# A change to a kernel

A Trainium2 kernel in Tile. Each change is traced through the code before it is run; then its result is given, and at the end why.

## The kernel

This version passes the check below. Parts that the changes do not touch are left out, as marked.

~~~python
# ... lines 1 to 5 stand in the diff
from concourse.masks import make_identity
from concourse._compat import with_exitstack
F32 = mybir.dt.float32
U32 = mybir.dt.uint32
I32 = mybir.dt.int32
BF16 = mybir.dt.bfloat16
AF = mybir.ActivationFunctionType
ALU = mybir.AluOpType
AX = mybir.AxisListType
P = 128
HEADS = 8
CHUNK = 64
KNN = 30
EPS = 1e-5
TINY = 1e-20
NEG = -1e9
# ... lines 22 to 27 stand in the diff
    x_d, ctx_d, mask_d = aps["x"], aps["ctx_4096"], aps["mask_Bx1x4096_ff1"]
    B, C, T = x_d.shape
    assert C == P and T == 1024
    NJ = T // P
    NH = T // 512
    NCH = T // CHUNK
    E = NJ * KNN
    SL = 32
    DH = C // HEADS
    const = ctx.enter_context(tc.tile_pool(name="const", bufs=1))
    dram = ctx.enter_context(tc.tile_pool(name="dram", bufs=1, space=bass.MemoryType.DRAM))
    ident = const.tile([P, P], F32, tag="ident", name="ident")
    make_identity(nc, ident)
    identb = const.tile([P, P], BF16, tag="identb", name="identb")
    nc.vector.tensor_copy(identb, ident)
    hmask = const.tile([P, HEADS], F32, tag="hmask", name="hmask")
    nc.gpsimd.memset(hmask, 1.0)
    nc.gpsimd.affine_select(
        out=hmask, in_=hmask, compare_op=ALU.is_ge, fill=0.0, base=0,
        pattern=[[-DH, HEADS]], channel_multiplier=1,
    )
    nc.gpsimd.affine_select(
        out=hmask, in_=hmask, compare_op=ALU.is_ge, fill=0.0, base=DH - 1,
        pattern=[[DH, HEADS]], channel_multiplier=-1,
    )
    neghalf = const.tile([P, 3], F32, tag="neghalf", name="neghalf")
    nc.vector.memset(neghalf, -0.5)
    avg = const.tile([P, P], F32, tag="avg", name="avg")
    nc.vector.memset(avg, 1.0 / P)
    ones3 = const.tile([P, P], BF16, tag="ones3", name="ones3")
# ... lines 58 to 60 left out
    left = NEG
    for _ in range(3):
        m, e = math.frexp(left)
        piece = math.ldexp(round(m * 256.0), e - 8)
        pieces.append(piece)
        left -= piece
    assert left == 0.0
    neg3 = const.tile([P, 1], F32, tag="neg3", name="neg3")
    nc.gpsimd.memset(neg3, pieces[2])
    for i in (1, 0):
        nc.gpsimd.affine_select(
            out=neg3, in_=neg3, compare_op=ALU.is_ge, fill=pieces[i], base=-1 - i,
            pattern=[[0, 1]], channel_multiplier=1,
        )
    pi = const.tile([P, 4], I32, tag="pi", name="pi")
# ... lines 76 to 78 left out
    pf = const.tile([P, 8], F32, tag="pf", name="pf")
    nc.vector.tensor_copy(pf[:, 0:3], pi[:, 0:3])
    pcol, lo_p, n4c = pf[:, 0:1], pf[:, 3:4], pf[:, 4:5]
    nc.vector.tensor_scalar(pf[:, 5:6], pf[:, 2:3], 24.0, None, ALU.is_lt)
    nc.vector.tensor_scalar_add(lo_p, pf[:, 1:2], 1.0)
    nc.vector.tensor_mul(lo_p, lo_p, pf[:, 5:6])
    nc.vector.tensor_scalar_add(lo_p, lo_p, -1.0)
    nc.vector.tensor_sub(n4c, pcol, pf[:, 2:3])
    nc.vector.tensor_scalar_mul(n4c, n4c, 1.0 / 32.0)
# ... lines 88 to 95 stand in the diff
        out=sel, in_=sel, compare_op=ALU.is_ge, fill=0.0, base=0,
        pattern=[[-32, 4], [-8, 3]], channel_multiplier=1,
    )
    nc.gpsimd.affine_select(
        out=sel, in_=sel, compare_op=ALU.is_ge, fill=0.0, base=7,
        pattern=[[32, 4], [8, 3]], channel_multiplier=-1,
    )
    sel2 = sel.rearrange("p e c -> p (e c)")
    win = const.tile([P, 3 * C], F32, tag="win", name="win")
    nc.sync.dma_start(win, aps["W_inT"])
    wout = const.tile([P, C], F32, tag="wout", name="wout")
    nc.sync.dma_start(wout, aps["W_outT"])
    cols = const.tile([P, 5], F32, tag="cols", name="cols")
    b_in = aps["L0_xattn_b_in"]
    for i in range(3):
        nc.sync.dma_start(cols[:, i : i + 1], b_in[i * C : (i + 1) * C].unsqueeze(1))
    nc.sync.dma_start(cols[:, 3:4], aps["L0_xattn_b_out"].unsqueeze(1))
    nc.vector.tensor_scalar_mul(cols[:, 4:5], cols[:, 0:1], 1.0 / math.sqrt(DH))
    bk, bv, bo, bq = cols[:, 1:2], cols[:, 2:3], cols[:, 3:4], cols[:, 4:5]
    bkm = const.tile([P, HEADS], F32, tag="bkm", name="bkm")
    nc.vector.tensor_scalar(bkm, hmask, bk, None, ALU.mult)
    def spread(name, n):
        t = const.tile([P, n], F32, tag=name, name=name)
# ... lines 119 to 121 left out
        nc.sync.dma_start(t, w.partition_broadcast(P))
# ... lines 123 to 130 left out
    we = const.tile([P, 6, 3], F32, tag="we", name="we")
    nc.vector.tensor_add(we, w1[:, :, 0:3], w1[:, :, 3:6])
    nc.vector.tensor_add(we, we, wm.to_broadcast([P, 6, 3]))
    wef = we.rearrange("p j f -> p (j f)")
    def linear(dst, srcs, w, first):
        nc.scalar.mul(dst, srcs[0], w[:, first : first + 1])
        for i, s in enumerate(srcs[1:], 1):
            nc.vector.scalar_tensor_tensor(
                dst, s, w[:, first + i : first + i + 1], dst, ALU.mult, ALU.add
            )
    def root(pool, dst, v, shape, tag):
        rc = pool.tile(shape, F32, tag=f"{tag}_rc", name=f"{tag}_rc")
        nc.scalar.activation(dst, v, AF.Sqrt)
        nc.vector.reciprocal(rc, dst)
        nc.gpsimd.tensor_mul(rc, rc, v)
        nc.gpsimd.tensor_add(rc, rc, dst)
        nc.gpsimd.tensor_scalar(dst, rc, 0.5, None, ALU.mult)
    x1_d = [dram.tile([P, T], F32, tag=f"x1_{b}", name=f"x1_{b}") for b in range(B)]
    xt_d = [dram.tile([P, T], F32, tag=f"xt_{b}", name=f"xt_{b}") for b in range(B)]
    sph_d = [dram.tile([P, 3 * E], F32, tag=f"sph_{b}", name=f"sph_{b}") for b in range(B)]
    hl_d = [
        [dram.tile([2 * SL, P], BF16, tag=f"hl_{b}_{j}", name=f"hl_{b}_{j}") for j in range(NJ)]
        for b in range(B)
    ]
    nb_d = [
        dram.tile([4, 2 * SL, NJ, 32], BF16, tag=f"nb_{b}", name=f"nb_{b}") for b in range(B)
    ]
    st1 = const.tile([P, 6, B, 6], F32, tag="st1", name="st1")
    PAIRS = ((0, 1), (0, 2), (1, 2))
    with ExitStack() as part:
# ... lines 161 to 170 stand in the diff
            nc.gpsimd.memset(v, 0.0)
            vxs.append(v)
            for name, rows in (("mb3", mb3s), ("nx3", nx3s)):
# ... lines 174 to 221 stand in the diff
                for c in range(8):
                    t0 = (g * 8 + c) * CHUNK
                    for d in range(2):
                        nc.tensor.matmul(
                            ps[d * CHUNK : (d + 1) * CHUNK, c, :, :],
                            cx[:, t0 : t0 + CHUNK],
                            win[:, 2 * C : 3 * C].rearrange(
                                "p (a e f) -> p a e f", e=2, f=DH
                            )[:, :, d, :],
                            start=True,
                            stop=True,
                        )
                for d in range(2):
# ... lines 235 to 241 stand in the diff
            nc.tensor.matmul(ps, win[:, 0:C], cx[:, sl], start=True, stop=True)
            nc.scalar.activation(qT, ps, AF.Identity, bias=bq, scale=1.0 / math.sqrt(DH))
            kx = p2.tile([P, HEADS, 512], F32, tag="kx", name=f"kx_{b}_{h}")
            ps = ps_1.tile([P, 512], F32, tag="ps1", name=f"ps_k_{b}_{h}")
            nc.tensor.matmul(ps, win[:, C : 2 * C], cx[:, sl], start=True, stop=True)
            for i in range(HEADS):
                nc.scalar.activation(
                    kx[:, i, :], ps, AF.Identity,
                    bias=bkm[:, i : i + 1], scale=hmask[:, i : i + 1],
                )
            proj[b, h] = (qT, kx)
        def scores(s):
            b, h, pr = s // NJ, s % NJ // 4, s % 4
            qT, kx = proj[b, h]
            sc = ps_sc.tile([P, HEADS, CHUNK], F32, tag="sc", name=f"sc_{s}")
            for e in range(2):
                te = pr * P + e * CHUNK
                tg = h * 512 + te
                dst = sc[e * CHUNK : (e + 1) * CHUNK, :, :]
                nc.tensor.matmul(
                    dst, qT[:, te : te + CHUNK], kx[:, :, te : te + CHUNK],
                    start=True, stop=False,
                )
                nc.tensor.matmul(
                    dst,
                    ones3[:, 0:CHUNK],
                    mb3s[b % 2][:, tg : tg + CHUNK]
                    .unsqueeze(1)
                    .to_broadcast([P, HEADS, CHUNK]),
                    start=False,
                    stop=True,
                )
            pairs[s] = sc
        def exponents(s):
            sc = pairs[s]
            mx = p2.tile([P, HEADS], F32, tag="mx", name=f"mx_{s}")
            nc.vector.tensor_reduce(mx, sc, AX.X, ALU.max, negate=True)
            pr_t = p2.tile([P, HEADS, CHUNK], F32, tag="pr", name=f"pr_{s}")
            sm = p2.tile([P, HEADS, 1], F32, tag="sm", name=f"sm_{s}")
            for i in range(HEADS):
                nc.scalar.activation(
                    pr_t[:, i, :], sc[:, i, :], AF.Exp, bias=mx[:, i : i + 1],
# ... lines 284 to 306 stand in the diff
                        vxs[b % 2][:, ch, hp, :, :],
                        pts[:, hp, e * CHUNK : (e + 1) * CHUNK],
# ... lines 309 to 330 stand in the diff
        def norm1(b):
            mv = p2.tile([P, 2], F32, tag="lnmv", name=f"lnmv_{b}")
# ... lines 333 to 340 stand in the diff
            nc.vector.reciprocal(rc, sd)
            nc.gpsimd.tensor_mul(rc, rc, mv[:, 1:2])
# ... lines 343 to 355 stand in the diff
                for c in range(4):
                    t0 = (g * 4 + c) * P
                    nc.tensor.transpose(px[:, c, :], r[:, t0 : t0 + P], ident)
                nc.scalar.copy(xt[:, g * 512 : (g + 1) * 512], px.rearrange("p a b -> p (a b)"))
# ... lines 360 to 367 stand in the diff
                nc.tensor.matmul(
# ... lines 369 to 375 stand in the diff
        def eight(s, i):
            ds, top, idx = near[s]
            sl = slice(i * 8, (i + 1) * 8)
            nc.vector.max(top[:, sl], ds)
# ... lines 380 to 401 stand in the diff
            for e in range(4):
                nc.sync.dma_start(
                    lb[e * 32 : (e + 1) * 32, :],
                    d[SL + e * 8 : SL + (e + 1) * 8, :]
# ... lines 406 to 419 stand in the diff
                pg = ps_g.tile([P, 512], F32, tag="g", name=f"ps_g_{s}_{r}")
                for i in range(3):
                    for e in range(4):
                        nc.tensor.matmul(
                            pg[e * 32 : (e + 1) * 32, :],
                            tp[:, i, :],
                            oh[:, e * 1024 + r * 512 : e * 1024 + (r + 1) * 512],
                            start=(i == 0),
                            stop=(i == 2),
                        )
                pgs.append(pg)
            near[s] = (lb, pgs)
# ... lines 432 to 438 stand in the diff
                    lb[:, r * 512 : (r + 1) * 512], lo_p, pg, ALU.is_equal, ALU.mult,
                )
                for k in range(r * 4, r * 4 + 4):
                    nc.tensor.matmul(
                        pr.rearrange("p (e k) c -> p k e c", k=8)[:, k],
                        mk[:, k, :],
                        sel2,
# ... lines 446 to 483 stand in the diff
            G.tensor_scalar(sph[:, 0, :], rc[:, 0, :], 0.5, None, ALU.mult)
            G.tensor_scalar(ax[:, 0, :], rc[:, 1, :], 0.5, None, ALU.mult)
# ... lines 486 to 511 stand in the diff
            for i, (u, v) in enumerate(PAIRS):
                s = p1.tile([P, E], F32, tag=f"h_s{i}", name=f"h_s{i}_{b}")
                G.tensor_add(s, sph[:, u, :], sph[:, v, :])
                sums.append(s)
            yield
            for c in range(3):
                V.bn_stats(st1[:, c, b, :], sph[:, c, :])
            yield
# ... lines 520 to 593 stand in the diff
        nc.scalar.activation(
            dst, src, AF.Identity, bias=s[:, i : i + 1], scale=a[:, i : i + 1]
        )
        nc.vector.scalar_tensor_tensor(dst, dst, SLOPE, dst, ALU.mult, ALU.max)
    with ExitStack() as part:
        q1 = part.enter_context(tc.tile_pool(name="q1", bufs=1))
        q2 = part.enter_context(tc.tile_pool(name="q2", bufs=2))
        ps_q = part.enter_context(tc.tile_pool(name="ps_q", bufs=2, space=bass.MemoryType.PSUM))
        S = q1.tile([P, B, 3, E], F32, tag="S", name="S")
        for b in range(B):
            nc.sync.dma_start(S[:, b, :, :].rearrange("p c e -> p (c e)"), sph_d[b])
        def moments(layer, n, stats):
            name = f"bn{layer}"
            t = lambda tag, m: q1.tile([P, m], F32, tag=f"{name}{tag}", name=f"{name}{tag}")
            mv = q1.tile([P, n, 2], F32, tag=f"{name}mv", name=f"{name}mv")
            for i in range(n):
                nc.vector.bn_aggr(mv[:, i, :], stats[:, i, :, :])
            m, v, vs = t("m", n), t("v", n), t("vs", n)
            pm = ps_q.tile([P, n], F32, tag="psq", name=f"{name}pm")
            nc.vector.tensor_copy(v, mv[:, :, 0])
# ... lines 614 to 617 left out
            nc.vector.tensor_add(v, v, mv[:, :, 1])
# ... lines 619 to 622 left out
        def norm(layer, n, m, v):
# ... lines 624 to 628 left out
            sd = q1.tile([P, n], F32, tag=f"{name}sd", name=f"{name}sd")
# ... lines 630 to 682 left out
        a2, s2 = norm(1, 3, *moments(1, 3, st2))
# ... lines 684 to 694 left out
    r1 = ctx.enter_context(tc.tile_pool(name="r1", bufs=1))
    r2 = ctx.enter_context(tc.tile_pool(name="r2", bufs=2))
    r3 = ctx.enter_context(tc.tile_pool(name="r3", bufs=3))
    ps_s = ctx.enter_context(tc.tile_pool(name="ps_s", bufs=3, space=bass.MemoryType.PSUM))
# ... lines 699 to 714 left out
    def weights(b):
        hi = r2.tile([P, NJ, 32], BF16, tag="hi", name=f"hi_{b}")
        co = r2.tile([P, NJ, 32], BF16, tag="co", name=f"co_{b}")
        for a in range(4):
            rows = slice(a * 32, (a + 1) * 32)
# ... lines 720 to 725 left out
        m = r2.tile([P, NJ, 1], F32, tag="am", name=f"am_{b}")
# ... lines 727 to 733 left out
        at = r2.tile([P, NJ, 32], F32, tag="at", name=f"at_{b}")
# ... lines 735 to 743 left out
    built, held, sums = {}, {}, {}
    def build(t):
        b, j = t // NJ, t % NJ
        if j == 0:
            held[b] = weights(b)
        hi, co, ap = held[b]
        h32 = r3.tile([P, 1, 32, 32], BF16, tag="h32", name=f"h32_{t}")
        nc.scalar.copy(h32[:, 0], hi[:, j, :].unsqueeze(2).to_broadcast([P, 32, 32]))
        oh = r3.tile([P, 32, 4, 32], BF16, tag="oh", name=f"oh3_{t}")
        nc.vector.tensor_tensor(
            oh.rearrange("p g a i -> p a g i"),
            h32.to_broadcast([P, 4, 32, 32]),
            ihi.to_broadcast([P, 4, 32, 32]),
            ALU.is_equal,
        )
        yield
        eq = r2.tile([P, 32, 32], BF16, tag="eq", name=f"eq_{t}")
        nc.vector.tensor_tensor(
            eq, co[:, j : j + 1, :].to_broadcast([P, 32, 32]), ilo, ALU.is_equal
        )
        bm = r3.tile([P, 3, 32, 32], BF16, tag="bm", name=f"bm_{t}")
        for i in range(3):
            nc.vector.tensor_mul(
                bm[:, i], eq, ap[:, i, j : j + 1, :].to_broadcast([P, 32, 32])
            )
        built[t] = (oh, bm)
    def load1(b):
        xb = r2.tile([P, T], F32, tag="x1", name=f"x1r_{b}")
        nc.sync.dma_start(xb, x1_d[b])
# ... lines 773 to 798 stand in the diff
        nc.vector.tensor_add(xs, xs, acc.rearrange("p c g a -> p c a g"))
        if h == NH - 1:
            nc.sync.dma_start(out[b], xb)
    loaded = {0: load1(0)}
    NT = B * NJ
# ... lines 804 to 848 stand in the diff
    import concourse.tile as _tile
    from concourse import mybir as _mybir
    from concourse.bass_utils import run_bass_kernel_spmd as _run
    given = {k: _np.asarray(v) for k, v in inputs.items()}
    given["W_inT"] = given.pop("L0_xattn_W_in").T
    given["W_outT"] = given.pop("L0_xattn_W_out").T
    nc = _bacc.Bacc("TRN2", target_bir_lowering=False, num_devices=1)
    arrays, aps = {}, {}
    for name, a in given.items():
        a = _np.ascontiguousarray(a)
        arrays[f"in_{name}_dram"] = a
        aps[name] = nc.dram_tensor(
# ... lines 861 to 867 left out
~~~

## The check

Each version is built for the chip and then run in the instruction-level simulator with its race detector on. The run must end, and the outputs must be finite and agree with the reference within bounds. A version can fail by a data race, a semaphore race, a deadlock, NaN or inf, wrong values, a read of memory that it has not written, or a refusal by the build. The simulator fills memory that was never written with NaN and refuses most reads of bytes that still belong to an earlier tile. Tile gives a tile its slot at its first write; tiles of one tag take their slots in the order in which the code first writes them, while other ready work may be reordered; a deadlock over slots is found when the kernel is built.

## Change 1, to the kernel above

~~~diff
--- before.py
+++ after.py
@@ -1,5 +1,5 @@
 import math
-from contextlib import ExitStack
+from contextlib import ExitStack, contextmanager
 import concourse.bass as bass
 import concourse.tile as tile
 from concourse import mybir
@@ -22,6 +22,26 @@
 SLOPE = 0.2
 GONE = -3.0e38
 PI = math.pi
+@contextmanager
+def written_order(tc):
+    block = tc.nc.cur_bb
+    traced = block.bb.instructions
+    last = traced[-1]
+    yield
+    assert tc.nc.cur_bb is block
+    start = next(k for k in reversed(range(len(traced))) if traced[k] is last) + 1
+    before = {}
+    for i in traced[start:]:
+        if i.engine in before:
+            tc.add_manual_dep(
+                i,
+                before[i.engine].name,
+                mybir.DependencyInfo(
+                    mybir.DependencyClass.NoSync, mybir.DependencyReason.DATA
+                ),
+                reason="written order",
+            )
+        before[i.engine] = i
 @with_exitstack
 def kernel_body(ctx: ExitStack, tc: tile.TileContext, aps: dict, out: bass.AP):
     nc = tc.nc
@@ -88,8 +108,10 @@
     after0, after1 = pf[:, 6:7], pf[:, 7:8]
     nc.vector.tensor_scalar(after0, pcol, 1.0, None, ALU.is_ge)
     nc.vector.tensor_scalar(after1, pcol, 2.0, None, ALU.is_ge)
-    self2 = const.tile([P, 2], BF16, tag="self2", name="self2")
-    nc.vector.tensor_copy(self2, pcol.to_broadcast([P, 2]))
+    own2 = const.tile([P, NJ, 2, 2], BF16, tag="own2", name="own2")
+    nc.vector.tensor_copy(own2[:, :, 0, :], pcol.unsqueeze(2).to_broadcast([P, NJ, 2]))
+    for j in range(NJ):
+        nc.vector.memset(own2[:, j, 1, :], float(j))
     sel = const.tile([P, 4, 3], F32, tag="sel", name="sel")
     nc.gpsimd.memset(sel, 1.0)
     nc.gpsimd.affine_select(
@@ -161,10 +183,10 @@
         p1 = part.enter_context(tc.tile_pool(name="p1", bufs=1))
         p2 = part.enter_context(tc.tile_pool(name="p2", bufs=2))
         p3 = part.enter_context(tc.tile_pool(name="p3", bufs=3))
-        ps_pd = part.enter_context(tc.tile_pool(name="ps_pd", bufs=1, space=bass.MemoryType.PSUM))
+        ps_pd = part.enter_context(tc.tile_pool(name="ps_pd", bufs=2, space=bass.MemoryType.PSUM))
         ps_sc = part.enter_context(tc.tile_pool(name="ps_sc", bufs=1, space=bass.MemoryType.PSUM))
         ps_g = part.enter_context(tc.tile_pool(name="ps_g", bufs=2, space=bass.MemoryType.PSUM))
-        ps_1 = part.enter_context(tc.tile_pool(name="ps_1", bufs=3, space=bass.MemoryType.PSUM))
+        ps_1 = part.enter_context(tc.tile_pool(name="ps_1", bufs=2, space=bass.MemoryType.PSUM))
         vxs, mb3s, nx3s = [], [], []
         for i in range(2):
             v = p1.tile([P, NCH, 4, 2, DH], F32, tag=f"vx{i}", name=f"vx{i}")
@@ -174,48 +196,59 @@
                 m = p1.tile([P, T], BF16, tag=f"{name}{i}", name=f"{name}{i}")
                 nc.gpsimd.memset(m, 0.0)
                 rows.append(m)
-        def load(b):
-            cx = p2.tile([P, T], F32, tag="cx", name=f"cx_{b}", bufs=3)
+        def load_ctx(b):
+            cx = p2.tile([P, T], F32, tag="cx", name=f"cx_{b}")
             nc.sync.dma_start(cx, ctx_d[b])
+            per[b] = dict(cx=cx)
+        def load_rest(b):
             xb = p2.tile([P, T], F32, tag="xb", name=f"xb_{b}")
             nc.sync.dma_start(xb, x_d[b])
             mb = p2.tile([P, T], F32, tag="mb", name=f"mb_{b}")
             nc.sync.dma_start(mb, mask_d[b, 0].partition_broadcast(P))
-            return cx, xb, mb
-        def prepare(b, cx):
+            per[b].update(xb=xb, mb=mb)
+        def squares(b):
+            cx = per[b]["cx"]
             sq = p1.tile([P, T], F32, tag="sq", name=f"sq_{b}")
             nc.scalar.activation(sq, cx, AF.Square)
-            nx3 = nx3s[b % 2]
             nf = p1.tile([3, T], F32, tag="nf", name=f"nf_{b}")
-            nt = p1.tile([3, T], F32, tag="sq", name=f"nt_{b}")
             for h in range(NH):
                 sl = slice(h * 512, (h + 1) * 512)
                 pn = ps_1.tile([3, 512], F32, tag="ps1", name=f"ps_n_{b}_{h}")
                 nc.tensor.matmul(pn, neghalf, sq[:, sl], start=True, stop=True)
                 nc.scalar.copy(nf[:, sl], pn)
-            for after in (after0, after1):
-                nc.gpsimd.tensor_copy(nx3[0:3, :], nf)
-                nc.gpsimd.tensor_scalar(nt, nx3[0:3, :], after[0:3, :], None, ALU.mult)
-                nc.gpsimd.tensor_sub(nf, nf, nt)
-            nc.gpsimd.tensor_copy(nx3[0:3, :], nf)
             pc = ps_1.tile([P, NJ, 4], F32, tag="ps1", name=f"ps_c_{b}")
             for j in range(NJ):
                 nc.tensor.transpose(pc[:, j, 0:3], cx[0:3, j * P : (j + 1) * P], ident[0:3, 0:3])
             tf = p2.tile([P, 3, NJ], F32, tag="tf", name=f"tf_{b}")
             nc.scalar.copy(tf, pc[:, :, 0:3].rearrange("p j c -> p c j"))
+            per[b].update(nf=nf, tf=tf)
+        def split_squares(b, turn):
+            nx3, nf = nx3s[b % 2], per[b]["nf"]
+            if turn < 2:
+                after = (after0, after1)[turn]
+                nt = p1.tile([3, T], F32, tag="nt", name=f"nt_{b}_{turn}")
+                nc.gpsimd.tensor_copy(nx3[0:3, :], nf)
+                nc.gpsimd.tensor_scalar(nt, nx3[0:3, :], after[0:3, :], None, ALU.mult)
+                nc.gpsimd.tensor_sub(nf, nf, nt)
+            else:
+                nc.gpsimd.tensor_copy(nx3[0:3, :], nf)
+        def split_channels(b):
             tp = p2.tile([P, 3, 32], BF16, tag="tp", name=f"tp_{b}", bufs=3)
+            tf = per[b]["tf"]
             nc.gpsimd.memset(tp, 0.0)
             for i in range(3):
                 dst = tp[:, i, 0:24].rearrange("p (c j) -> p c j", c=3)
                 nc.gpsimd.tensor_copy(dst, tf)
                 if i < 2:
                     nc.gpsimd.tensor_sub(tf, tf, dst)
-            return nx3, tp
+            rel = p2.tile([P, 3, E], F32, tag="rel", name=f"rel_{b}")
+            per[b].update(tp=tp, rel=rel)
+        def mask_bias(b):
+            nc.gpsimd.tensor_scalar(
+                mb3s[b % 2][0:3, :], per[b]["mb"][0:3, :], 0.0, neg3[0:3, :], ALU.is_le, ALU.mult
+            )
         def values(b):
-            cx, xb, mb = per[b][0]
-            nc.gpsimd.tensor_scalar(
-                mb3s[b % 2][0:3, :], mb[0:3, :], 0.0, neg3[0:3, :], ALU.is_le, ALU.mult
-            )
+            cx = per[b]["cx"]
             vx = vxs[b % 2]
             for g in range(NCH // 8):
                 ps = ps_1.tile([P, 8, 4, DH], F32, tag="ps1", name=f"ps_v_{b}_{g}")
@@ -235,7 +268,7 @@
                     rows = slice(d * CHUNK, (d + 1) * CHUNK)
                     nc.scalar.copy(vx[rows, g * 8 : g * 8 + 8, :, d, :], ps[rows])
         def project(b, h):
-            cx = per[b][0][0]
+            cx = per[b]["cx"]
             sl = slice(h * 512, (h + 1) * 512)
             qT = p2.tile([P, 512], F32, tag="qT", name=f"qT_{b}_{h}")
             ps = ps_1.tile([P, 512], F32, tag="ps1", name=f"ps_q_{b}_{h}")
@@ -284,23 +317,29 @@
                     accum_out=sm[:, i, :],
                 )
             pairs[s] = (pr_t, sm)
-        def attend(s):
-            b, h, pr = s // NJ, s % NJ // 4, s % 4
-            pr_t, sm = pairs.pop(s)
+        def normalize(s):
+            pr_t, sm = pairs[s]
             nc.vector.reciprocal(sm, sm)
             nc.gpsimd.tensor_mul(pr_t, pr_t, sm.to_broadcast([P, HEADS, CHUNK]))
-            flat = pr_t.rearrange("p h k -> p (h k)")
+        def turned(s):
+            flat = pairs[s][0].rearrange("p h k -> p (h k)")
             pt = ps_1.tile([P, 4, P], F32, tag="ps1", name=f"ps_pt_{s}")
             for hp in range(4):
                 nc.tensor.transpose(pt[:, hp, :], flat[:, hp * P : (hp + 1) * P], ident)
+            pairs[s] = pt
+        def turned_copy(s):
             pts = p2.tile([P, 4, P], F32, tag="pts", name=f"pts_{s}")
-            nc.scalar.copy(pts, pt)
+            nc.scalar.copy(pts, pairs[s])
+            pairs[s] = pts
+        def attend(s):
+            b, h, pr = s // NJ, s % NJ // 4, s % 4
+            pts = pairs.pop(s)
             if pr == 0:
-                outs[b, h] = ps_1.tile([P, 512], F32, tag="ot", name=f"ps_ot_{b}_{h}", bufs=1)
-            ot = outs[b, h]
+                outs[b, h] = p2.tile([P, 512], F32, tag="ots", name=f"ots_{b}_{h}")
+            ot = ps_1.tile([P, P], F32, tag="ps1", name=f"ps_ot_{s}")
             for e in range(2):
                 ch = (h * 512 + pr * P) // CHUNK + e
-                o0 = pr * P + e * CHUNK
+                o0 = e * CHUNK
                 for hp in range(4):
                     nc.tensor.matmul(
                         ot[hp * 32 : (hp + 1) * 32, o0 : o0 + CHUNK],
@@ -309,22 +348,23 @@
                         start=True,
                         stop=True,
                     )
-            if pr == 3:
-                ots = p2.tile([P, 512], F32, tag="ots", name=f"ots_{b}_{h}", bufs=1)
-                nc.scalar.activation(ots, outs.pop((b, h)), AF.Identity, bias=bv)
-                y = ps_1.tile([P, 512], F32, tag="ps1", name=f"ps_y_{b}_{h}")
-                nc.tensor.matmul(y, wout, ots, start=True, stop=True)
-                outs[b, h] = y
+            nc.scalar.activation(
+                outs[b, h][:, pr * P : (pr + 1) * P], ot, AF.Identity, bias=bv
+            )
+        def attended(b, h):
+            y = ps_1.tile([P, 512], F32, tag="ps1", name=f"ps_y_{b}_{h}")
+            nc.tensor.matmul(y, wout, outs.pop((b, h)), start=True, stop=True)
+            ys = p2.tile([P, 512], F32, tag="ys", name=f"ys_{b}_{h}", bufs=1)
+            nc.scalar.activation(ys, y, AF.Identity, bias=bo)
+            outs[b, h] = ys
         def residual(b, h):
-            cx, xb, mb = per[b][0]
+            xb, mb = per[b]["xb"], per[b]["mb"]
             sl = slice(h * 512, (h + 1) * 512)
-            ym = p2.tile([P, 512], F32, tag="ym", name=f"ym_{b}_{h}", bufs=1)
-            nc.vector.scalar_tensor_tensor(
-                ym, outs.pop((b, h)), bo, mb[:, sl], ALU.add, ALU.mult
-            )
-            nc.gpsimd.tensor_add(xb[:, sl], xb[:, sl], ym)
+            ys = outs.pop((b, h))
+            nc.gpsimd.tensor_mul(ys, ys, mb[:, sl])
+            nc.gpsimd.tensor_add(xb[:, sl], xb[:, sl], ys)
         def moments1(b, h):
-            xb = per[b][0][1]
+            xb = per[b]["xb"]
             if h == 0:
                 norms[b] = p2.tile([P, NH, 6], F32, tag="lnst", name=f"lnst_{b}")
             nc.vector.bn_stats(norms[b][:, h, :], xb[:, h * 512 : (h + 1) * 512])
@@ -333,8 +373,10 @@
             nc.vector.bn_aggr(mv, norms[b])
             sd = p2.tile([P, 1], F32, tag="lnsd", name=f"lnsd_{b}")
             nc.gpsimd.tensor_scalar(mv[:, 1:2], mv[:, 1:2], EPS, None, ALU.add)
+            norms[b] = (mv, sd)
+        def norm_root(b):
+            mv, sd = norms[b]
             nc.scalar.activation(sd, mv[:, 1:2], AF.Sqrt)
-            norms[b] = (mv, sd)
         def norm2(b):
             mv, sd = norms[b]
             rc = p2.tile([P, 1], F32, tag="lnrc", name=f"lnrc_{b}")
@@ -343,13 +385,16 @@
             nc.gpsimd.tensor_add(rc, rc, sd)
             nc.gpsimd.tensor_scalar(sd, rc, 0.5, None, ALU.mult)
         def norm3(b):
+            mv, sd = norms[b]
+            nc.vector.reciprocal(sd, sd)
+            nc.gpsimd.tensor_scalar(mv[:, 0:1], mv[:, 0:1], sd, -1.0, ALU.mult, ALU.mult)
+        def norm4(b):
             mv, sd = norms.pop(b)
-            nc.vector.reciprocal(sd, sd)
-            r = per[b][0][1]
-            nc.gpsimd.tensor_scalar(r, r, mv[:, 0:1], sd, ALU.subtract, ALU.mult)
+            r = per[b]["xb"]
+            nc.scalar.activation(r, r, AF.Identity, bias=mv[:, 0:1], scale=sd)
             nc.sync.dma_start(x1_d[b], r)
         def transposed(b):
-            r = per[b][0][1]
+            r = per[b]["xb"]
             xt = p2.tile([P, T], F32, tag="xt", name=f"xt_{b}", bufs=1)
             for g in range(NJ // 4):
                 px = ps_1.tile([P, 4, C], F32, tag="ps1", name=f"ps_x_{b}_{g}")
@@ -360,8 +405,8 @@
             nc.sync.dma_start(xt_d[b], xt)
         def distances(s):
             b, j = s // NJ, s % NJ
-            cx, nx3 = per[b][0][0], per[b][1]
-            ds = p3.tile([P, T], F32, tag="ds", name=f"ds_{s}")
+            cx, nx3 = per[b]["cx"], nx3s[b % 2]
+            pds = []
             for h in range(NH):
                 pd = ps_pd.tile([P, 512], F32, tag="pd", name=f"pd_{s}_{h}")
                 sl = slice(h * 512, (h + 1) * 512)
@@ -369,7 +414,12 @@
                     pd, cx[:, j * P : (j + 1) * P], cx[:, sl], start=True, stop=False
                 )
                 nc.tensor.matmul(pd, ones3, nx3[:, sl], start=False, stop=True)
-                nc.scalar.copy(ds[:, sl], pd)
+                pds.append(pd)
+            near[s] = pds
+        def distances_copy(s):
+            ds = p3.tile([P, T], F32, tag="ds", name=f"ds_{s}")
+            for h, pd in enumerate(near[s]):
+                nc.scalar.copy(ds[:, h * 512 : (h + 1) * 512], pd)
             top = p3.tile([P, SL], F32, tag="top", name=f"top_{s}")
             idx = p3.tile([P, SL], U32, tag="idx", name=f"idx_{s}")
             near[s] = (ds, top, idx)
@@ -380,22 +430,29 @@
             nc.vector.max_index(idx[:, sl], top[:, sl], ds)
             if i < 3:
                 nc.vector.match_replace(ds, top[:, sl], ds, GONE)
-        def spread_indices(s):
-            b, j = s // NJ, s % NJ
+        def split_indices(s):
             idx = near[s][2]
             hu = ps_1.tile([P, 2, SL], U32, tag="ps1", name=f"hu_{s}")
             nc.vector.tensor_scalar(hu[:, 0, :], idx, P - 1, None, ALU.bitwise_and)
             nc.vector.tensor_scalar(hu[:, 1, :], idx, 7, None, ALU.logical_shift_right)
+            near[s] = hu
+        def turn_indices(s):
             hl = p3.tile([P, 2, SL], BF16, tag="hl", name=f"hl_{s}")
-            nc.scalar.copy(hl, hu)
-            nc.scalar.copy(hl[:, 0, KNN:SL], self2)
-            nc.gpsimd.memset(hl[:, 1, KNN:SL], float(j))
+            nc.scalar.copy(hl, near[s])
+            nc.scalar.copy(hl[:, :, KNN:SL], own2[:, s % NJ])
             pt = ps_1.tile([2 * SL, P], BF16, tag="ps1", name=f"ps_hl_{s}")
             nc.tensor.transpose(pt, hl.rearrange("p a s -> p (a s)"), identb)
+            near[s] = pt
+        def spread_indices(s):
+            b, j = s // NJ, s % NJ
             ht = p3.tile([2 * SL, P], BF16, tag="ht", name=f"ht_{s}")
-            nc.scalar.copy(ht, pt)
+            nc.scalar.copy(ht, near[s])
             d = hl_d[b][j]
             nc.sync.dma_start(d, ht)
+            nc.sync.dma_start(
+                nb_d[b].rearrange("a s j g -> s a j g")[:, :, j, :],
+                ht.rearrange("s (a g) -> s a g", a=4),
+            )
             hb = p2.tile([P, SL * P], BF16, tag="hb", name=f"hb_{s}", bufs=3)
             nc.sync.dma_start(hb, d[0:SL, :].rearrange("s n -> (s n)").partition_broadcast(P))
             lb = p3.tile([P, 8 * P], BF16, tag="lb", name=f"lb_{s}", bufs=2)
@@ -406,14 +463,10 @@
                     .rearrange("s n -> (s n)")
                     .partition_broadcast(32),
                 )
-            nc.sync.dma_start(
-                nb_d[b].rearrange("a s j g -> s a j g")[:, :, j, :],
-                ht.rearrange("s (a g) -> s a g", a=4),
-            )
             near[s] = (hb, lb)
         def onehot(s):
             oh, lb = near[s]
-            tp = per[s // NJ][2]
+            tp = per[s // NJ]["tp"]
             nc.vector.tensor_scalar(oh, oh, pcol, None, ALU.is_equal)
             pgs = []
             for r in range(2):
@@ -432,7 +485,7 @@
         def masked(s):
             lb, pgs = near[s]
             mk = p2.tile([P, 8, P], F32, tag="mk", name=f"mk_{s}")
-            pr = ps_1.tile([P, SL, 3], F32, tag="ps1", name=f"ps_r_{s}")
+            pr = ps_1.tile([P, SL, 3], F32, tag="psr", name=f"ps_r_{s}", bufs=1)
             for r, pg in enumerate(pgs):
                 nc.vector.scalar_tensor_tensor(
                     mk[:, r * 4 : r * 4 + 4, :].rearrange("p k n -> p (k n)"),
@@ -446,38 +499,44 @@
                         start=True,
                         stop=True,
                     )
-            own = p2.tile([P, 1, 3], F32, tag="own", name=f"own_{s}")
-            nc.scalar.copy(own, pr[:, KNN : KNN + 1, :])
-            near[s] = (pr, own)
+            near[s] = pr
+        def found(s):
+            got = p2.tile([P, SL, 3], F32, tag="got", name=f"got_{s}")
+            nc.scalar.copy(got, near[s])
+            near[s] = got
         def relative(s):
             b, j = s // NJ, s % NJ
-            pr, own = near.pop(s)
-            nc.vector.tensor_sub(
-                per[b][3][:, :, j * KNN : (j + 1) * KNN].rearrange("p c k -> p k c"),
-                pr[:, 0:KNN, :],
-                own.to_broadcast([P, KNN, 3]),
+            got = near.pop(s)
+            nc.gpsimd.tensor_sub(
+                per[b]["rel"][:, :, j * KNN : (j + 1) * KNN].rearrange("p c k -> p k c"),
+                got[:, 0:KNN, :],
+                got[:, KNN : KNN + 1, :].to_broadcast([P, KNN, 3]),
             )
         def features(b):
-            rel = per[b][3]
+            rel = per[b]["rel"]
             ft = lambda tag: p1.tile([P, 2, E], F32, tag=f"f_{tag}", name=f"f_{tag}_{b}")
             half = lambda tag: p1.tile([P, E], F32, tag=f"h_{tag}", name=f"h_{tag}_{b}")
             V, G = nc.vector, nc.gpsimd
             sph = p2.tile([P, 3, E], F32, tag="sph", name=f"sph_{b}")
             sqr = p1.tile([P, 3, E], F32, tag="f_sqr", name=f"f_sqr_{b}")
             nc.scalar.activation(sqr, rel, AF.Square)
+            ax, fy, ay = ft("ax"), ft("fy"), ft("ay")
+            nc.scalar.activation(ax[:, 1, :], rel[:, 0, :], AF.Abs)
+            nc.scalar.copy(fy[:, 0, :], rel[:, 2, :])
+            nc.scalar.copy(fy[:, 1, :], rel[:, 1, :])
+            nc.scalar.activation(ay, fy, AF.Abs)
             s2 = ft("s2")
             G.tensor_add(s2[:, 1, :], sqr[:, 0, :], sqr[:, 1, :])
             G.tensor_add(s2[:, 0, :], s2[:, 1, :], sqr[:, 2, :])
             vv, rr = ft("vv"), ft("rr")
             G.tensor_scalar(vv, s2, TINY, None, ALU.max)
+            yield
+            left = half("left")
             nc.scalar.activation(rr, vv, AF.Sqrt)
+            G.tensor_scalar(left, rel[:, 0, :], 0.0, None, ALU.is_lt)
+            G.tensor_scalar(s2, s2, TINY, None, ALU.is_ge)
+            yield
             rc = ft("sw")
-            ax, fy, ay = ft("ax"), ft("fy"), ft("ay")
-            nc.scalar.activation(ax[:, 1, :], rel[:, 0, :], AF.Abs)
-            nc.scalar.copy(fy[:, 0, :], rel[:, 2, :])
-            nc.scalar.copy(fy[:, 1, :], rel[:, 1, :])
-            nc.scalar.activation(ay, fy, AF.Abs)
-            yield
             V.reciprocal(rc, rr)
             G.tensor_mul(rc, rc, vv)
             G.tensor_add(rc, rc, rr)
@@ -486,26 +545,27 @@
             yield
             big, t, swap = ft("vv"), ft("rr"), ft("sw")
             V.scalar_tensor_tensor(big, ay, 1e-30, ax, ALU.max, ALU.max)
+            V.reciprocal(big, big)
             V.tensor_tensor(t, ay, ax, ALU.min)
-            yield
-            V.reciprocal(big, big)
             G.tensor_mul(t, t, big)
-            nc.scalar.activation(t, t, AF.Arctan)
             G.tensor_sub(swap, ay, ax)
             G.tensor_scalar(swap, swap, 0.0, None, ALU.is_gt)
+            G.tensor_scalar(fy, fy, 0.0, 2.0, ALU.is_ge, ALU.mult)
+            yield
+            nc.scalar.activation(t, t, AF.Arctan)
+            G.tensor_scalar(fy, fy, -1.0, None, ALU.add)
+            yield
             turn = ft("ax")
             G.tensor_scalar(turn, t, -2.0, PI / 2, ALU.mult, ALU.add)
             G.tensor_mul(turn, turn, swap)
             G.tensor_add(t, t, turn)
-            left, back = half("left"), half("back")
-            G.tensor_scalar(left, rel[:, 0, :], 0.0, None, ALU.is_lt)
+            yield
+            back = half("back")
             G.tensor_scalar(back, t[:, 1, :], -2.0, PI, ALU.mult, ALU.add)
             G.tensor_mul(back, back, left)
             G.tensor_add(t[:, 1, :], t[:, 1, :], back)
-            G.tensor_scalar(fy, fy, 0.0, 2.0, ALU.is_ge, ALU.mult)
-            G.tensor_scalar(fy, fy, -1.0, None, ALU.add)
             G.tensor_mul(t, t, fy)
-            G.tensor_scalar(s2, s2, TINY, None, ALU.is_ge)
+            yield
             G.tensor_mul(sph[:, 1:3, :], t, s2)
             nc.sync.dma_start(sph_d[b], sph.rearrange("p c e -> p (c e)"))
             sums = []
@@ -520,74 +580,97 @@
             for i, s in enumerate(sums):
                 V.bn_stats(st1[:, 3 + i, b, :], s)
         per, proj, pairs, outs, norms, near, feats = {}, {}, {}, {}, {}, {}, {}
-        def begin(b):
-            loaded = load(b)
-            nx3, tp = prepare(b, loaded[0])
-            rel = p2.tile([P, 3, E], F32, tag="rel", name=f"rel_{b}")
-            per[b] = (loaded, nx3, tp, rel)
         extras = {}
-        def plan(step, place, f, *args):
-            extras.setdefault((step, place), []).append((f, args))
+        def plan(step, f, *args):
+            extras.setdefault(step, []).append((f, args))
         def turn(b):
+            if b not in feats:
+                feats[b] = features(b)
             next(feats[b], None)
-        def start_features(b):
-            feats[b] = features(b)
-            next(feats[b])
         S = B * NJ
         for b in range(B):
             t0 = b * NJ
             if b > 0:
-                plan(t0 - 4, 0, begin, b)
-                plan(t0 - 3, 4, values, b)
-                plan(t0 - 2, 4, project, b, 0)
-            plan(t0 + 2, 4, project, b, 1)
+                plan(t0 - 6, load_ctx, b)
+                plan(t0 - 4, load_rest, b)
+                plan(t0 - 5, squares, b)
+                plan(t0 - 4, split_squares, b, 0)
+                plan(t0 - 3, split_squares, b, 1)
+                plan(t0 - 2, split_squares, b, 2)
+                plan(t0 - 2, split_channels, b)
+                plan(t0 - 2, mask_bias, b)
+                plan(t0 - 3, values, b)
+                plan(t0 - 2, project, b, 0)
+            plan(t0 + 2, project, b, 1)
             for h in range(NH):
                 done = t0 + 4 * h + 4
-                plan(done, 2, residual, b, h)
-                plan(done, 4, moments1, b, h)
-            plan(t0 + 9, 2, norm1, b)
-            plan(t0 + 10, 0, norm2, b)
-            plan(t0 + 10, 4, norm3, b)
-            plan(t0 + 11, 3, transposed, b)
-            plan(t0 + 9, 4, start_features, b)
-            for step, place in ((11, 2), (12, 2), (12, 3), (14, 2), (15, 2)):
-                plan(t0 + step, place, turn, b)
-        begin(0)
-        values(0)
-        project(0, 0)
-        scores(0)
-        distances(0)
-        for s in range(S + NJ + 1):
-            def extra(place):
-                for f, args in extras.pop((s, place), []):
-                    f(*args)
-            extra(0)
-            if s < S:
+                plan(done, attended, b, h)
+                plan(done + 1, residual, b, h)
+                plan(done + 2, moments1, b, h)
+            plan(t0 + 10, norm1, b)
+            plan(t0 + 11, norm_root, b)
+            plan(t0 + 12, norm2, b)
+            plan(t0 + 13, norm3, b)
+            plan(t0 + 13, norm4, b)
+            plan(t0 + 14, transposed, b)
+            for i in range(10):
+                plan(t0 + 11 + i, turn, b)
+        def step(s):
+            now = 0 <= s < S
+            past = lambda lag: 0 <= s - lag < S
+            if now:
                 exponents(s)
-            if 2 <= s < S + 2:
+            if past(1):
+                turn_indices(s - 1)
+            if now:
+                eight(s, 0)
+            if s + 1 < S:
+                distances(s + 1)
+            if past(1):
+                spread_indices(s - 1)
+                turned(s - 1)
+            if s + 1 < S:
+                distances_copy(s + 1)
+            if past(1):
+                turned_copy(s - 1)
+            if past(3):
+                found(s - 3)
+            if past(2):
                 onehot(s - 2)
-            if s < S:
-                eight(s, 0)
-            extra(1)
-            if 2 <= s < S + 2:
+            if past(1):
+                attend(s - 1)
+            if now:
+                eight(s, 1)
+            if s + 1 < S and s >= 0:
+                scores(s + 1)
+            if past(2):
                 masked(s - 2)
-            if s < S:
-                eight(s, 1)
-            extra(2)
-            if s < S:
-                attend(s)
-                if s + 1 < S:
-                    distances(s + 1)
+            if now:
+                normalize(s)
                 eight(s, 2)
-            extra(3)
-            if 2 <= s < S + 2:
-                relative(s - 2)
-            if s + 1 < S:
-                scores(s + 1)
-            if s < S:
+            if past(3):
+                relative(s - 3)
+            for f, args in extras.pop(s, []):
+                f(*args)
+            if now:
                 eight(s, 3)
-                spread_indices(s)
-            extra(4)
+                split_indices(s)
+        with written_order(tc):
+            load_ctx(0)
+            load_rest(0)
+            squares(0)
+            for i in range(3):
+                split_squares(0, i)
+            split_channels(0)
+            mask_bias(0)
+            values(0)
+            project(0, 0)
+            scores(0)
+            distances(0)
+            distances_copy(0)
+            for s in range(S + 21 - NJ):
+                step(s)
+            assert not extras, extras.keys()
     epool = ctx.enter_context(tc.tile_pool(name="epool", bufs=1))
     Z = epool.tile([P, B, E], F32, tag="Z", name="Z")
     def lrelu(dst, src, a, s, i):
@@ -773,26 +856,28 @@
         xt = r2.tile([P, NJ, C], F32, tag="xt", name=f"xtr_{b}")
         nc.sync.dma_start(xt.rearrange("p j c -> p (j c)"), xt_d[b])
         xh = r2.tile([P, 3, NJ, C], BF16, tag="xh", name=f"xh_{b}")
-        xr = r1.tile([P, NJ, C], F32, tag="xr", name=f"xr_{b}")
-        nc.scalar.copy(xh[:, 0], xt)
-        nc.gpsimd.tensor_sub(xr, xt, xh[:, 0])
-        nc.scalar.copy(xh[:, 1], xr)
-        nc.gpsimd.tensor_sub(xr, xr, xh[:, 1])
-        nc.scalar.copy(xh[:, 2], xr)
-        return xb, xt, xh
+        for i in range(3):
+            nc.scalar.copy(xh[:, i], xt)
+            if i < 2:
+                nc.gpsimd.tensor_sub(xt, xt, xh[:, i])
+        return xb, xh
     def product(b, h):
-        xb, xt, xh = loaded[b]
-        am, al = sums.pop((b, h))
+        xh = loaded[b][1]
+        al = sums.pop((b, h)).rearrange("p n i (l a) -> p i l n a", a=4)
         acc = ps_a.tile([P, 4, 32, 4], F32, tag="acc", name=f"acc_{b}_{h}")
-        flat = acc.rearrange("p c g a -> p (c g) a")
-        of = lambda t: t.rearrange("p n (l a) -> p l n a", a=4)
-        for l in range(8):
-            nc.tensor.matmul(flat, xt[:, l, :], of(am)[:, l], start=(l == 0), stop=False)
-            for i in range(3):
-                nc.tensor.matmul(
-                    flat, xh[:, i, l, :], of(al)[:, l], start=False, stop=(l == 7 and i == 2)
-                )
-        return acc
+        terms = [(l, i, k) for l in range(NJ) for i in range(3) for k in range(3)]
+        for n, (l, i, k) in enumerate(terms):
+            nc.tensor.matmul(
+                acc.rearrange("p c g a -> p (c g) a"),
+                xh[:, k, l, :],
+                al[:, i, l],
+                start=(n == 0),
+                stop=(n == len(terms) - 1),
+            )
+            if n == len(terms) - 1:
+                closing.append((b, h, acc))
+            elif n % 5 == 4:
+                yield
     def finish(b, h, acc):
         xb = loaded[b][0]
         xs = xb[:, h * 512 : (h + 1) * 512].rearrange("p (c a g) -> p c a g", c=4, a=4)
@@ -804,45 +889,48 @@
     for t in range(2):
         for _ in build(t):
             pass
-    closing = None
-    for t in range(NT + 1):
-        if t < NT:
-            b, j = t // NJ, t % NJ
-            h, c = j // 4, j % 4
-            if c == 0:
-                sums[b, h] = (
-                    r2.tile([P, P, 32], F32, tag="am", name=f"am_{b}_{h}"),
-                    r2.tile([P, P, 32], BF16, tag="al", name=f"al_{b}_{h}"),
+    closing = []
+    adding = iter(())
+    for t in range(NT):
+        b, j = t // NJ, t % NJ
+        h, c = j // 4, j % 4
+        if c == 0:
+            if t > 0:
+                for _ in adding:
+                    pass
+                adding = product((t - 1) // NJ, (t - 1) % NJ // 4)
+            sums[b, h] = r2.tile([P, P, 3, 32], BF16, tag="al", name=f"al_{b}_{h}")
+        if j == 4 and b + 1 < B:
+            loaded[b + 1] = load1(b + 1)
+        al = sums[b, h]
+        oh, bm = built.pop(t)
+        coming = build(t + 2) if t + 2 < NT else iter(())
+        for u in range(4):
+            ps = ps_s.tile([P, 8, P], F32, tag="pss", name=f"pss_{t}_{u}")
+            for g in range(8):
+                nc.tensor.matmul(
+                    ps[:, g, 0:96],
+                    oh[:, u * 8 + g].rearrange("p a i -> p (a i)"),
+                    bm[:, :, :, u * 8 + g].rearrange("p i q -> p (i q)"),
+                    start=True,
+                    stop=True,
                 )
-            if j == 4 and b + 1 < B:
-                loaded[b + 1] = load1(b + 1)
-            am, al = sums[b, h]
-            oh, bm = built.pop(t)
-            coming = build(t + 2) if t + 2 < NT else iter(())
-            for u in range(4):
-                ps = ps_s.tile([P, 8, P], F32, tag="pss", name=f"pss_{t}_{u}")
-                for g in range(8):
-                    nc.tensor.matmul(
-                        ps[:, g, 0:96],
-                        oh[:, u * 8 + g].rearrange("p a i -> p (a i)"),
-                        bm[:, :, :, u * 8 + g].rearrange("p i q -> p (i q)"),
-                        start=True,
-                        stop=True,
-                    )
-                if u % 2 == 0:
-                    next(coming, None)
-                rows = slice(c * 32 + u * 8, c * 32 + u * 8 + 8)
-                nc.scalar.copy(am[:, rows, :], ps[:, :, 0:32])
-                nc.scalar.copy(al[:, rows, :], ps[:, :, 64:96])
-                nc.vector.tensor_add(am[:, rows, :], am[:, rows, :], ps[:, :, 32:64])
-        if closing is not None:
-            finish(*closing)
-            closing = None
-        if t % 4 == 0 and t > 0:
-            pb, ph = (t - 1) // NJ, (t - 1) % NJ // 4
-            closing = (pb, ph, product(pb, ph))
-    if closing is not None:
-        finish(*closing)
+                if g % 8 == 7:
+                    next(adding, None)
+            if u % 2 == 0:
+                next(coming, None)
+            rows = slice(c * 32 + u * 8, c * 32 + u * 8 + 8)
+            nc.scalar.copy(
+                al[:, rows].rearrange("p n i q -> p n (i q)"), ps[:, :, 0:96]
+            )
+        while closing:
+            finish(*closing.pop())
+    for _ in adding:
+        pass
+    for _ in product(B - 1, NH - 1):
+        pass
+    while closing:
+        finish(*closing.pop())
 def kernel(**inputs):
     import numpy as _np
     import concourse.bacc as _bacc
~~~

### Trace

1. Hunks in order.
 - Import of `contextmanager`, and `written_order`: within the block, each traced instruction gets a NoSync edge to the previous one of the same engine.
 - `self2` becomes `own2` [P, 8, 2, 2] BF16.
 - PSUM pools: `ps_pd` 1 to 2 buffers, `ps_1` 3 to 2.
 - `load`/`prepare` are split into `load_ctx`, `load_rest`, `squares`, `split_squares`, `split_channels`, and `mask_bias` is taken out of `values`; `cx` falls from 3 buffers to p2's 2.
 - `attend` is split into `normalize`, `turned`, `turned_copy`, `attend`, `attended`; tag `ot` goes, `ots` gets 2 buffers, `ys` replaces `ym`.
 - `norm1` to `norm4` are spread out, and the final normalization moves to ScalarE.
 - `distances`, the index functions, `masked`/`found`/`relative` are split; new tags `psr` (1 buffer) and `got`.
 - `features` is cut into more yields.
 - The plan and the main loop are rewritten as `step(s)`.
 - The last part has one BF16 `al` [P, P, 3, 32] and a 72-term `product` generator.

2. PSUM banks in the first part. Before: 1 (pd) + 1 (sc) + 2 (g) + 3 (ps1) + 1 (ot) = 8. After: 2 + 1 + 2 + 2 (ps1) + 1 (psr) = 8. Each tile is at most 512 fp32, one bank, so the eight banks suffice.

3. `own2`: does it hold what `self2` and the memset gave? `own2[:, :, 0, :]` takes pcol broadcast to [P, 8, 2], and row 1 takes `float(j)`. `hl[:, :, KNN:SL]` is [P, 2, 2] and so is `own2[:, s % NJ]`. Values up to 127 are exact in BF16. pcol was written by `nc.vector.tensor_copy(pf[:, 0:3], pi[:, 0:3])`. Same values as before.

4. Since every engine now keeps trace order, slots become a strict question: a tile's first write waits for the release of an older tile of its tag, so the safe case is that all accessors of the tile `bufs` earlier stand earlier in the trace. Otherwise an engine can be stuck ahead of the accessor. Each tag is tested on that rule.

5. ps1, two slots, within step s. `hu` from `split_indices(s-1)` is live on entry; `turn_indices(s-1)` reads it and writes `ps_hl`, the second slot. `spread_indices(s-1)` reads `ps_hl`, then `turned(s-1)` writes pt, `turned_copy` reads it, and `attend(s-1)` writes and copies out `ot`. The extras allocate one tile and copy it at once. `split_indices(s)` comes last. Never more than two live: no cycle here.

6. Other PSUM tags. `sc` has one slot: `exponents(s)` reads it before `scores(s + 1)` writes. `pd` has two: `distances(s+1)` takes both, and `distances_copy(s+1)` drains them in the same step. `g` has two: `onehot(s-2)` fills both, and `masked(s-2)` reads them later in the step. `psr`: `found(s-3)` reads before `masked(s-2)` writes. All are in trace order.

7. `cx`, now two slots. `load_ctx(b)` runs at t0-6, which is step 10 counted from the start of batch b-2. The last reader of `cx_{b-2}` is `distances` of its eighth tile, in step 6 of that batch. For b=2: load at step 10, last read at step 6. The smaller count holds.

8. `xb`, two slots from p2. `plan(t0 - 4, load_rest, b)` makes the first write of `xb_b` by `nc.sync.dma_start(xb, x_d[b])`. For b=2, t0=16, so step 12. It needs the slot of `xb_0`. When are the last accessors of `xb_0`? `plan(t0 + 13, norm4, b)` with b=0: step 13, `nc.scalar.activation(r, r, ...)` followed by `nc.sync.dma_start(x1_d[b], r)`. `plan(t0 + 14, transposed, b)`: step 14, PE transposes reading r. Both r are `per[b]["xb"]`, the same tile.

9. So does the load at step 12 stand before accessors at 13 and 14? Yes. On the sync queue the order edge makes the x1_d store of batch 0 (step 13) follow the xb_2 load (step 12). The xb_2 load waits for the release of `xb_0`, and that release depends on all accessors, among them the same x1_d store. This is a cycle: load waits for store, store is behind load on one engine. The old plan had `begin` at t0-4, also step 12, but `norm3` at t0+10 and `transposed` at t0+11, ahead of it.

10. Could the order edges spare this pair? `written_order` encloses the whole `step` loop, and `before[i.engine]` chains every instruction of an engine, DMAs on sync included. Nothing exempts a DMA. The condition is B ≥ 3, since `xb_2` must exist. B is read from `x_d.shape` and is not printed as a number. The parity buffers `vxs[b % 2]` and the former three `cx` buffers make sense only with more than two batches.

11. The rest, briefly. `mb_0` is last read by `residual(0, 1)` at step 9, before step 12: fine. `ys`, one slot: `attended` at done, `residual` at done+1, next `attended` at done+4. `qT`/`kx`: `project(b, 1)` at t0+2 takes the slot of (b-1, 1), whose last `scores` ran at t0-2. `hb`, `lb`, `ds` and `pr` tiles are consumed within their slots.

12. `features`: turns at t0+11 to t0+20, nine yields. The next batch starts at t0+19, after batch b's multiply with `s2` in turn 8 (t0+18). The f_ tags with one slot are therefore free in trace order. The last turn is S+12, and `range(S + 21 - NJ)` reaches S+12, so `assert not extras` holds.

13. Last part: `al` is 128·96·2 = 24 KiB a slot, equal to the former am 16 KiB + al 8 KiB. `product` has 72 terms with 14 yields, over 16 calls in four trips; it is drained before the third `al` slot is taken. Nine BF16 products cover the three by three pieces. Nothing found here.

14. Weighing: the one fault is the xb slot cycle between the load of batch b at t0-4 and the store and transposes of batch b-2 at its steps 13 and 14. With three or more batches it is certain on every schedule, since the order is forced, and it would be found when the kernel is built. With B ≤ 2 nothing else found would stop it. The forecast is a deadlock over slots.

Verdict before the run: it deadlocks (chance of passing: 13 in 100).

### Result

The version deadlocked.

~~~text
DeadlockException: Deadlock detected!
Tile xb_2_2304 (needed by I-2305, InstDMACopy from kernel.py::205) is waiting for a slot of tag 'xb' of pool 'p2' (bufs=2); all of that tag's slots are held by xb_0_570, xb_1_1193.
If the tiles on a line above must be live at the same time, raise bufs= for their tag or give some of them another tag.
  line 952, in kernel: with _tile.TileContext(nc) as tc:
~~~

## Trying a fix

Steps 8 to 10 found it: `xb_2_2304`, wanted by I-2305, is the load at step 12, while `xb_0_570` has accessors at 13 and 14. The x load must follow both; the mask must stay early for `mask_bias`. Splitting them needs no third slot.

~~~diff
--- before.py
+++ after.py
@@ -201,10 +201,12 @@
             nc.sync.dma_start(cx, ctx_d[b])
             per[b] = dict(cx=cx)
-        def load_rest(b):
+        def load_x(b):
             xb = p2.tile([P, T], F32, tag="xb", name=f"xb_{b}")
             nc.sync.dma_start(xb, x_d[b])
+            per[b].update(xb=xb)
+        def load_mask(b):
             mb = p2.tile([P, T], F32, tag="mb", name=f"mb_{b}")
             nc.sync.dma_start(mb, mask_d[b, 0].partition_broadcast(P))
-            per[b].update(xb=xb, mb=mb)
+            per[b].update(mb=mb)
         def squares(b):
             cx = per[b]["cx"]
@@ -593,5 +595,6 @@
             if b > 0:
                 plan(t0 - 6, load_ctx, b)
-                plan(t0 - 4, load_rest, b)
+                plan(t0 - 4, load_mask, b)
+                plan(t0 - 1, load_x, b)
                 plan(t0 - 5, squares, b)
                 plan(t0 - 4, split_squares, b, 0)
@@ -658,5 +661,6 @@
         with written_order(tc):
             load_ctx(0)
-            load_rest(0)
+            load_x(0)
+            load_mask(0)
             squares(0)
             for i in range(3):
~~~

For batch 2 the x load moves to step 15, behind the store at 13 and the transposes at 14, and still precedes `residual(2, 0)` at step 21. The mask stays at step 12, after its old tile's last read at 9 and before `mask_bias` at 14. No bytes or slots are added. Other printed tags recount without a cycle; what remains is a fault hidden by the build stop, such as one in a left-out line. Chance of passing: 86 in 100.

The patched version passed the check.

The run confirms that the `xb` cycle is gone and that no second fault stood behind it for the check; it was not run on a chip. The patch cures the fault and keeps the change's split and its forced order. It gives up lead time: batch 2's x load stands three steps later, behind the transposes of batch 0. A third `xb` slot would take 4 KiB more per partition, which the SBUF total does not leave free; no run tested it.

## Why change 1 failed

Tile gives a slot back only after all accessors of the old tile, and `written_order` in the code forbids an engine to run a later instruction first. A load that waits for a slot must therefore not stand ahead, on its own queue, of a store that holds the slot. Before the change the plan traced `norm3` and `transposed` of batch b-2 ahead of `begin`, and no edge kept ready work from being reordered.

On a chip. The build stops while the instructions are being ordered, so no program exists and nothing reaches a chip.

The trace in hindsight. The forecast was right, with the real cause. Steps 8 and 9 decided it, and both hold. Step 10 inferred B ≥ 3, since B is not printed as a number; `xb_2` in the message settles it. That sync DMAs take part in the chain follows from `before[i.engine]`, and the message fits it. The trace named no second fault, and the patched version passed the check, so none showed behind the first.

To carry over. When an edit fixes the order per engine, or under such an order moves a tile's last users later or the next first write into its slot earlier, recompute for each rotating tag the step of that first write, by a load or by a compute instruction, against the step of the last access to the old tile, a store on the loading queue included.
